# First version of a single-core raw Bass kernel for a Flamingo-style gated block: cross-attention, layernorm, top-1 routing and a gathered mixture-of-experts FFN

A Trainium2 kernel in raw Bass, reviewed for correctness before it was run.

## The reference

~~~python
import numpy as np
import jax
import jax.numpy as jnp
def _softmax(x, axis=-1):
    return jax.nn.softmax(x, axis=axis)
def _gelu(x):
    return jax.nn.gelu(x, approximate=True)
def _silu(x):
    return jax.nn.silu(x)
def _sigmoid(x):
    return jax.nn.sigmoid(x)
def _layernorm(x, axis=-1, eps=1e-05):
    m = jnp.mean(x, axis=axis, keepdims=True)
    v = jnp.var(x, axis=axis, keepdims=True)
    return (x - m) / jnp.sqrt(v + eps)
def _scatter_add(tgt, idx, src, axis=0):
    return tgt.at[idx].add(src)
def _segment_sum(src, seg, n):
    return jax.ops.segment_sum(src, seg, n)
kernel_name = 'mk_flamingo_gated_d1_seqx_r4_bbd7c3'
def setup_inputs(seed: int=0):
    np.random.seed(seed)
    _w = jnp.asarray
    def _rec_inputs():
        import jax
        import jax.numpy as jnp
        _rk = jax.random.key(seed)
        x = 7.22e-05 + 1 * jax.random.normal(jax.random.fold_in(_rk, 1), (8, 256, 256), jnp.float32)
        _lenS = 256 - jax.random.randint(jax.random.fold_in(_rk, 7), (8,), 0, max(1, 256 // 4) + 1, jnp.int32)
        _lenS2 = 120 - jax.random.randint(jax.random.fold_in(_rk, 8), (8,), 0, max(1, 120 // 4) + 1, jnp.int32)
        _ctx_1024P = jax.random.normal(jax.random.fold_in(_rk, 11), (8, 16, 256), jnp.float32)
        _ctx_1024c = jax.random.dirichlet(jax.random.fold_in(_rk, 511), 0.3 * jnp.ones((16,), jnp.float32), (8, 120))
        _ctx_1024t = jnp.einsum('bsk,bkd->bsd', _ctx_1024c, _ctx_1024P)
        _ctx_1024t = _ctx_1024t * jax.lax.rsqrt(jnp.mean(jnp.square(_ctx_1024t)) + 1e-12) * 0.953939
        ctx_1024 = -1.52775e-05 + 0.999936 * (_ctx_1024t + 0.3 * jax.random.normal(jax.random.fold_in(_rk, 611), (8, 120, 256), jnp.float32))
        _g = jax.random.normal(jax.random.fold_in(_rk, 9001), (2, 1), jnp.float32)
        _g = jnp.sign(_g) * jnp.maximum(jnp.abs(_g), 1.0) + (_g == 0) * 1.0
        g_xattn = _g[0]
        g_ffn = _g[1]
        return (x, ctx_1024, g_xattn, g_ffn)
    x, ctx_1024, g_xattn, g_ffn = _rec_inputs()
    def _L0_xattn_setup():
        import jax, jax.numpy as jnp
        import numpy as np
        HIDDEN = 256
        key = jax.random.key(seed)
        ks = jax.random.split(key, 8)
        s = 1.0 / np.sqrt(HIDDEN)
        return {'query': jax.random.normal(ks[0], (8, 256, HIDDEN), dtype=jnp.float32), 'ref': jax.random.normal(ks[1], (8, 1024, HIDDEN), dtype=jnp.float32), 'Wq': jax.random.normal(ks[2], (HIDDEN, HIDDEN), dtype=jnp.float32) * s, 'bq': jax.random.normal(ks[3], (HIDDEN,), dtype=jnp.float32) * s, 'Wk': jax.random.normal(ks[4], (HIDDEN, HIDDEN), dtype=jnp.float32) * s, 'bk': jax.random.normal(ks[5], (HIDDEN,), dtype=jnp.float32) * s, 'Wv': jax.random.normal(ks[6], (HIDDEN, HIDDEN), dtype=jnp.float32) * s, 'bv': jax.random.normal(ks[7], (HIDDEN,), dtype=jnp.float32) * s}
    _L0_xattn_all = _L0_xattn_setup()
    _L0_xattn_in = {k: v for k, v in _L0_xattn_all.items() if k in ('Wq', 'bq', 'Wk', 'bk', 'Wv', 'bv')}
    del _L0_xattn_all
    def _L0_ffn_setup():
        import jax, jax.numpy as jnp
        import numpy as np
        S, B, H, I, E = (128, 2, 256, 704, 8)
        key = jax.random.key(seed)
        ks = jax.random.split(key, 5)
        return {'hidden_states': jax.random.normal(ks[0], (S, B, H), dtype=jnp.float32), 'router_w': jax.random.normal(ks[1], (E, H), dtype=jnp.float32) * 0.02, 'gate_w': jax.random.normal(ks[2], (E, I, H), dtype=jnp.float32) * 0.02, 'up_w': jax.random.normal(ks[3], (E, I, H), dtype=jnp.float32) * 0.02, 'down_w': jax.random.normal(ks[4], (E, H, I), dtype=jnp.float32) * 0.02}
    _L0_ffn_all = _L0_ffn_setup()
    _L0_ffn_in = {k: v for k, v in _L0_ffn_all.items() if k in ('router_w', 'gate_w', 'up_w', 'down_w')}
    del _L0_ffn_all
    return {'x': x, 'ctx_1024': ctx_1024, 'g_xattn': g_xattn, 'g_ffn': g_ffn, 'L0_xattn_Wq': _L0_xattn_in['Wq'], 'L0_xattn_bq': _L0_xattn_in['bq'], 'L0_xattn_Wk': _L0_xattn_in['Wk'], 'L0_xattn_bk': _L0_xattn_in['bk'], 'L0_xattn_Wv': _L0_xattn_in['Wv'], 'L0_xattn_bv': _L0_xattn_in['bv'], 'L0_ffn_router_w': _L0_ffn_in['router_w'], 'L0_ffn_gate_w': _L0_ffn_in['gate_w'], 'L0_ffn_up_w': _L0_ffn_in['up_w'], 'L0_ffn_down_w': _L0_ffn_in['down_w']}
def reference(x, ctx_1024, g_xattn, g_ffn, L0_xattn_Wq, L0_xattn_bq, L0_xattn_Wk, L0_xattn_bk, L0_xattn_Wv, L0_xattn_bv, L0_ffn_router_w, L0_ffn_gate_w, L0_ffn_up_w, L0_ffn_down_w):
    import jax
    import jax.numpy as jnp
    def _L0_xattn_ref(query, ref, Wq, bq, Wk, bk, Wv, bv):
        import jax, jax.numpy as jnp
        import numpy as np
        HIDDEN = 256
        norm_fact = 1.0 / np.sqrt(HIDDEN).astype(np.float32)
        Q = query @ Wq + bq
        K = ref @ Wk + bk
        V = ref @ Wv + bv
        scores = jnp.einsum('bqh,bkh->bqk', Q, K)
        attn = jax.nn.softmax(scores, axis=-1) * norm_fact
        return jnp.einsum('bqk,bkh->bqh', attn, V)
    def _L0_ffn_ref(hidden_states, router_w, gate_w, up_w, down_w):
        import jax, jax.numpy as jnp
        import numpy as np
        S, B, H, I, E = (128, 2, 256, 704, 8)
        router_logits = jnp.einsum('sbh,eh->sbe', hidden_states, router_w)
        routing_indices = jnp.argmax(router_logits, axis=-1)
        out = jnp.zeros_like(hidden_states)
        for e in range(E):
            mask = (routing_indices == e)[..., None]
            xe = jnp.where(mask, hidden_states, 0.0)
            g = jnp.einsum('sbh,ih->sbi', xe, gate_w[e])
            u = jnp.einsum('sbh,ih->sbi', xe, up_w[e])
            ye = jnp.einsum('sbi,hi->sbh', jax.nn.silu(g) * u, down_w[e])
            out = out + jnp.where(mask, ye, 0.0)
        return out
    x = x + jnp.tanh(g_xattn[0]) * _L0_xattn_ref(_layernorm(x, axis=-1), ctx_1024, L0_xattn_Wq, L0_xattn_bq, L0_xattn_Wk, L0_xattn_bk, L0_xattn_Wv, L0_xattn_bv)
    x = x + jnp.tanh(g_ffn[0]) * _L0_ffn_ref(_layernorm(x, axis=-1), L0_ffn_router_w, L0_ffn_gate_w, L0_ffn_up_w, L0_ffn_down_w)
    return x
_drawn_inputs = setup_inputs
def setup_inputs(seed=0):
    import zlib
    import numpy as np
    out = dict(_drawn_inputs(seed))
    spreads = {}
    factors = {'L0_xattn_bq': 7.236, 'L0_xattn_bk': 8.0, 'L0_xattn_bv': 8.0}
    for name, (base, spread) in spreads.items():
        noise = np.random.default_rng([zlib.crc32(name.encode()), seed]).standard_normal(out[name].shape)
        drawn = base * np.exp(spread * noise) if base else spread * noise
        out[name] = jnp.asarray(drawn.astype(out[name].dtype))
    for name, factor in factors.items():
        out[name] = (out[name] * factor).astype(out[name].dtype)
    return out
~~~

## The kernel

A first version; none has passed the check yet.

The kernel folds the query and key projections into one matrix applied to the context. It runs attention over eight batches as a pipeline across PE, ACT and DVE, and stores each residual row with its second layernorm scale and bias to DRAM. Tokens are then sorted by expert into 23 tiles of 128 using one-hot matmuls. Each tile is gathered, run through its expert's resident fp32 weights and scattered to the output. Dead attention buffers are reused for the routing and expert phases so that all weights fit in SBUF.

~~~python
from contextlib import ExitStack
import concourse.bass as bass
from concourse import mybir
F32 = mybir.dt.float32
BF16 = mybir.dt.bfloat16
I32 = mybir.dt.int32
U32 = mybir.dt.uint32
ALU = mybir.AluOpType
ACT = mybir.ActivationFunctionType
AX_X = mybir.AxisListType.X
P = 128
B, S, H = 8, 256, 256
K = 120
N = B * S
E, I = 8, 704
C = H // P
TB = S // P
NTOK = N // P
NT = (N + E - 1 + E * (P - 1)) // P
HALF = I // 2
CI = (I + P - 1) // P
LAST = I - (CI - 1) * P
ROW = H + 2
RING = 4
EPS = 1e-5
MAGIC = 0x5F3759DF
NORM = H ** -0.5
def flamingo_moe(nc, x, ctxT, g_x, g_f, WqT, WkT, Wv, bv, WrT, Wgu, Wd, WdL, out):
    with ExitStack() as stack:
        def sb(name, shape, dt=F32):
            return stack.enter_context(nc.sbuf_tensor(name, shape, dt))
        def sem(name):
            return stack.enter_context(nc.semaphore(name))
        rows = nc.dram_tensor("x1_rows", (N + 1, ROW), F32, kind="Internal").ap()
        wgu = sb("wgu", [P, E, C, 4, HALF])
        wd = sb("wd", [P, E, CI, H])
        ctx_sb = sb("ctx_sb", [P, C, B * K])
        wqT = sb("wqT", [P, C, H + 1])
        wkT = sb("wkT", [P, C, H + 1])
        wv = sb("wv", [P, C, H])
        wrT = sb("wrT", [P, C, E])
        bvb = sb("bvb", [P, H])
        gates = sb("gates", [P, 2])
        tg = sb("tg", [P, 2])
        tgn = sb("tgn", [P, 1])
        ident = sb("ident", [P, P])
        ones_row = sb("ones_row", [1, P])
        tri = sb("tri", [P, P], BF16)
        ones_b = sb("ones_b", [P, P], BF16)
        iota_p = sb("iota_p", [P, 1])
        iota_lo = sb("iota_lo", [P, P])
        iota_hi = sb("iota_hi", [P, NTOK, NT])
        iota_t = sb("iota_t", [P, NTOK, NT])
        iota_e = sb("iota_e", [P, E])
        starts = sb("starts", [P, NT, E])
        zrow = sb("zrow", [1, ROW])
        MT = sb("MT", [P, C, H + 1])
        wqbk = sb("wqbk", [P, C + 1])
        A = sb("A", [P, C, B * K])
        brow = sb("brow", [1, B * K])
        V = sb("V", [K, B, H])
        xin = sb("xin", [P, NTOK, H])
        st1 = sb("st1", [P, NTOK, 6])
        mv1 = sb("mv1", [P, NTOK, 2])
        rs1 = sb("rs1", [P, NTOK])
        nm1 = sb("nm1", [P, NTOK])
        nwt = sb("nwt", [P, 4, NTOK])
        xn = sb("xn", [P, TB, H])
        xnT = sb("xnT", [P, C, S])
        negmax = sb("negmax", [P, TB])
        ssum = sb("ssum", [P, 2, TB])
        prob = sb("prob", [P, TB, K])
        pT = sb("pT", [K, S])
        orow = sb("orow", [P, 2, TB])
        x1 = sb("x1", [P, 2, TB, ROW])
        st2 = sb("st2", [P, TB, 6])
        mv2 = sb("mv2", [P, TB, 2])
        xn2, xn2T = wkT[:, :, 0:H], wv[:]
        top8 = sb("top8", [P, TB, 8])
        idx8 = sb("idx8", [P, TB, 8], U32)
        pick = sb("pick", [P, TB])
        oh = sb("oh", [P, NTOK, E], BF16)
        cum = sb("cum", [P, NTOK + 1, E], BF16)
        cnt = sb("cnt", [P, 5, E])
        cnt_i = sb("cnt_i", [P, 2, E], I32)
        slot = sb("slot", [P, NTOK])
        slot_i = sb("slot_i", [P, 3, NTOK], I32)
        slot_f = sb("slot_f", [P, 2, NTOK])
        tabf = sb("tabf", [P, NT])
        tab2 = sb("tab2", [P, NT])
        table = sb("table", [P, NT], I32)
        exf = sb("exf", [P, NT])
        expert = sb("expert", [P, NT], I32)
        free_x = xin[:].rearrange("p t h -> p (t h)")
        free_a = A[:].rearrange("p c n -> p (c n)")
        def part(room, start, *dims):
            size = 1
            for d in dims:
                size *= d
            names = " ".join("abc"[:len(dims)])
            view = room[:, start:start + size]
            if len(dims) > 1:
                view = view.rearrange(f"p ({names}) -> p {names}", **dict(zip("abc", dims)))
            return view, start + size
        free_c = ctx_sb[:].rearrange("p c n -> p (c n)")
        ohhi, at = part(free_c, 0, NTOK, NT)
        ohlo, _ = part(free_c[:, at:at + NTOK * P // 2].bitcast(BF16), 0, NTOK, P)
        at += NTOK * P // 2
        uv, _ = part(free_c[:, at:at + NTOK * NT].bitcast(BF16), 0, NTOK, 2, NT)
        free_q = wqT[:].rearrange("p c n -> p (c n)")
        past, at = part(free_q, 0, NT, E)
        rk, at = part(free_q, at, NTOK, E)
        xg, at = part(free_x, 0, RING, ROW)
        og, at = part(free_x, at, RING, H)
        xh, at = part(free_x, at, 2, H)
        xhT, at = part(free_x, at, 2, C, P)
        sg, at = part(free_x, at, I)
        hm, at = part(free_a, 0, I)
        hT, at = part(free_a, at, CI, P)
        ps = stack.enter_context(nc.psum_tensor("ps", [P, 8, 512], F32))
        d_x = [sem(f"d_x{i}") for i in range(B)]
        d_wq, d_ctx, d_sm, d_g = sem("d_wq"), sem("d_ctx"), sem("d_sm"), sem("d_g")
        d_w = [sem(f"d_w{e}") for e in range(E)]
        w_ready = sem("w_ready")
        k_pool = sem("k_pool")
        a_tg, v_tg = sem("a_tg"), sem("v_tg")
        t_mt, a_mt = sem("t_mt"), sem("a_mt")
        t_v, v_v = sem("t_v"), sem("v_v")
        t_a, a_a = sem("t_a"), sem("a_a")
        t_br, a_br = sem("t_br"), sem("a_br")
        v_chain = sem("v_chain")
        v_st1 = sem("v_st1")
        a_xn, t_t1, a_xnT = sem("a_xn"), sem("t_t1"), sem("a_xnT")
        t_s, v_max, a_exp = sem("t_s"), sem("v_max"), sem("a_exp")
        t_t2, a_pT, t_pv = sem("t_t2"), sem("a_pT"), sem("t_pv")
        v_x1, d_row = sem("v_x1"), [sem("d_row0"), sem("d_row1")]
        d_zrow = sem("d_zrow")
        a_xn2, t_t3, a_xn2T = sem("a_xn2"), sem("t_t3"), sem("a_xn2T")
        t_lg, v_oh = sem("t_lg"), sem("v_oh")
        t_rk, v_lo, t_tab, v_tab, v_exp = sem("t_rk"), sem("v_lo"), sem("t_tab"), sem("v_tab"), sem("v_exp")
        d_gath = [sem(f"d_gath{r}") for r in range(RING)]
        d_scat = [sem(f"d_scat{r}") for r in range(RING)]
        a_xh, t_tx, a_xhT = sem("a_xh"), sem("t_tx"), sem("a_xhT")
        t_gu, a_sg, v_h = sem("t_gu"), sem("a_sg"), sem("v_h")
        t_th, a_hT, v_hT = sem("t_th"), sem("a_hT"), sem("v_hT")
        t_y, v_out = sem("t_y"), sem("v_out")
        idle = {n: sem(f"idle_{n}") for n in ("pe", "act", "dve", "pool", "sp")}
        def after(eng, name, s, value):
            if isinstance(value, int):
                if value > 0:
                    eng.wait_ge(s, value)
            else:
                eng.wait_ge(s, value)
                eng.sem_inc(idle[name], 1)
        block = stack.enter_context(nc.Block())
        @block.sync
        def _(sp):
            def ap(t, c):
                return t.rearrange("(c p) n -> p c n", c=c)
            sp.dma_start(wkT[:], ap(WkT, C)).then_inc(d_wq, 16)
            sp.dma_start(wqT[:], ap(WqT, C)).then_inc(d_wq, 16)
            sp.dma_start(ctx_sb[:], ap(ctxT, C)).then_inc(d_ctx, 16)
            sp.dma_start(wv[:], ap(Wv, C)).then_inc(d_ctx, 16)
            xv = x.rearrange("b (t p) h -> b p t h", p=P)
            for b in range(B):
                sp.dma_start(xin[:, TB * b:TB * b + TB, :], xv[b]).then_inc(d_x[b], 16)
            for e in range(E):
                sp.dma_start(wgu[:, e].rearrange("p c g n -> p (c g n)"), Wgu[e]).then_inc(d_w[e], 16)
                sp.dma_start(wd[:, e, 0:CI - 1, :].rearrange("p c n -> p (c n)"), Wd[e]).then_inc(d_w[e], 16)
                sp.dma_start(wd[0:LAST, e, CI - 1, :], WdL[e]).then_inc(d_w[e], 16)
            sp.wait_ge(k_pool, 1)
            sp.dma_start(rows[N:N + 1, :], zrow[:]).then_inc(d_zrow, 16)
            rv = rows[0:N].rearrange("(b t p) h -> b p t h", p=P, t=TB)
            def store(i, par):
                after(sp, "sp", v_x1, i + 1)
                sp.dma_start(rv[bass.ds(i, 1)].rearrange("b p t h -> p (b t) h"), x1[:, par]).then_inc(d_row[par], 16)
            store(0, 0)
            store(1, 1)
            with sp.Fori(1, B // 2, 1) as h:
                store(2 * h, 0)
                store(2 * h + 1, 1)
            for e in range(E):
                sp.wait_ge(d_w[e], 48)
                sp.sem_inc(w_ready, 1)
        @block.gpsimd
        def _(pool):
            kinds = [
                lambda: pool.memset(zrow[:], 0.0),
                lambda: pool.memset(ident[:], 0.0),
                lambda: pool.memset(tri[:], 1.0),
                lambda: pool.memset(ones_b[:], 1.0),
                lambda: pool.memset(ones_row[:], 1.0),
                lambda: pool.memset(cum[:, 0, :], 0.0),
            ]
            for make in kinds:
                make().then_inc(k_pool, 1)
            fl = dict(allow_small_or_imprecise_dtypes=True)
            pool.wait_ge(k_pool, 6)
            pool.affine_select(out=ident[:], in_=ident[:], compare_op=ALU.not_equal, fill=1.0, base=0,
                               pattern=[[-1, P]], channel_multiplier=1).then_inc(k_pool, 1)
            pool.affine_select(out=tri[:], in_=tri[:], compare_op=ALU.is_gt, fill=0.0, base=0,
                               pattern=[[1, P]], channel_multiplier=-1).then_inc(k_pool, 1)
            pool.iota(iota_p[:], pattern=[[0, 1]], base=0, channel_multiplier=1, **fl).then_inc(k_pool, 1)
            pool.iota(iota_lo[:], pattern=[[1, P]], base=0, channel_multiplier=0, **fl).then_inc(k_pool, 1)
            pool.iota(iota_e[:], pattern=[[1, E]], base=0, channel_multiplier=0, **fl).then_inc(k_pool, 1)
            pool.iota(iota_hi[:], pattern=[[0, NTOK], [1, NT]], base=0, channel_multiplier=0, **fl).then_inc(k_pool, 1)
            pool.iota(iota_t[:], pattern=[[1, NTOK], [0, NT]], base=-NTOK, channel_multiplier=0, **fl).then_inc(k_pool, 1)
            pool.iota(starts[:], pattern=[[P, NT], [0, E]], base=0, channel_multiplier=0, **fl).then_inc(k_pool, 1)
            for par in range(2):
                pool.wait_ge(d_row[par], 16 * (B // 2))
            pool.wait_ge(d_zrow, 16)
            pool.wait_ge(v_tab, 1)
            idx = table
            def gather(j):
                pool.indirect_dma_start(
                    out=xg[:, j % RING, :], out_offset=None, in_=rows,
                    in_offset=bass.IndirectOffsetOnAxis(ap=idx[:, j:j + 1], axis=0)).then_inc(d_gath[j % RING], 16)
            def scatter(j):
                pool.indirect_dma_start(
                    out=out, out_offset=bass.IndirectOffsetOnAxis(ap=idx[:, j:j + 1], axis=0),
                    in_=og[:, j % RING, :], in_offset=None, bounds_check=N - 1,
                    oob_is_err=False).then_inc(d_scat[j % RING], 16)
            for j in range(RING):
                gather(j)
            for j in range(NT):
                pool.wait_ge(v_out, j + 1)
                if j + RING < NT:
                    gather(j + RING)
                scatter(j)
            for r in range(RING):
                pool.wait_ge(d_scat[r], 16 * len(range(r, NT, RING)))
        @block.scalar
        def _(act):
            act.dma_start(gates[:, 0:1], g_x.to_broadcast([P, 1])).then_inc(d_g, 16)
            act.dma_start(gates[:, 1:2], g_f.to_broadcast([P, 1])).then_inc(d_g, 16)
            act.dma_start(bvb[:], bv.to_broadcast([P, H])).then_inc(d_sm, 16)
            act.dma_start(wrT[:], WrT.rearrange("(c p) n -> p c n", c=C)).then_inc(d_sm, 16)
            act.wait_ge(d_g, 32)
            act.activation(tg[:], gates[:], ACT.Tanh).then_inc(a_tg, 1)
            act.wait_ge(t_mt, 1)
            for m in range(C):
                act.activation(MT[:, m, :], ps[:, 4 + m, 0:H + 1], ACT.Copy).then_inc(a_mt, 1)
            act.activation(wqbk[:, 0:C], ps[:, 4, 300:300 + C], ACT.Copy).then_inc(a_mt, 1)
            act.activation(wqbk[0:1, C:C + 1], ps[0:1, 5, 300:301], ACT.Copy).then_inc(a_mt, 1)
            act.wait_ge(a_mt, C + 2)
            for q in range(4):
                m, n = q // 2, q % 2
                act.wait_ge(t_a, q + 1)
                act.activation(A[:, m, 480 * n:480 * n + 480], ps[:, 4 + q, 0:480], ACT.Identity,
                               bias=wqbk[:, m:m + 1]).then_inc(a_a, 1)
            act.wait_ge(t_br, 1)
            for n in range(2):
                act.activation(brow[:, 480 * n:480 * n + 480], ps[0:1, n, 0:480], ACT.Identity,
                               bias=wqbk[0:1, C:C + 1]).then_inc(a_br, 1)
            def norm1(i):
                after(act, "act", t_t1, i)
                for k in range(TB):
                    t = bass.ds(TB * i + k, 1)
                    ins = act.activation(xn[:, k, :], xin[:, t, :].rearrange("p o h -> p (o h)"), ACT.Identity,
                                         scale=rs1[:, t], bias=nm1[:, t])
                ins.then_inc(a_xn, 1)
            def turned1(i):
                after(act, "act", t_t1, i + 1)
                after(act, "act", t_s, i)
                act.activation(xnT[:].rearrange("p c s -> p (c s)"), ps[:, 0, :], ACT.Copy).then_inc(a_xnT, 1)
            def exps(i, par):
                after(act, "act", v_max, i + 1)
                after(act, "act", t_t2, i)
                for k in range(TB):
                    ins = act.activation(prob[:, k, :], ps[:, 2, K * k:K * k + K], ACT.Exp,
                                         bias=negmax[:, k:k + 1], accum_out=ssum[:, par, k:k + 1])
                ins.then_inc(a_exp, 1)
            def turned2(i):
                after(act, "act", t_t2, i + 1)
                after(act, "act", t_pv, i)
                act.activation(pT[:], ps[0:K, 3, 0:S], ACT.Copy).then_inc(a_pT, 1)
            def norm2(i, par):
                after(act, "act", v_x1, i + 1)
                after(act, "act", t_t3, i)
                for k in range(TB):
                    ins = act.activation(xn2[:, k, :], x1[:, par, k, 0:H], ACT.Identity,
                                         scale=x1[:, par, k, H:H + 1], bias=x1[:, par, k, H + 1:H + 2])
                ins.then_inc(a_xn2, 1)
            def turned3(i):
                after(act, "act", t_t3, i + 1)
                after(act, "act", t_lg, i)
                act.activation(xn2T.rearrange("p c s -> p (c s)"), ps[:, 1, :], ACT.Copy).then_inc(a_xn2T, 1)
            act.wait_ge(v_st1, 1)
            norm1(0)
            turned1(0)
            norm1(1)
            def batch(i, par, first=False, last=False, normed=True):
                exps(i, par)
                if not last:
                    turned1(i + 1)
                if not first:
                    norm2(i - 1, 1 - par)
                turned2(i)
                if not first:
                    turned3(i - 1)
                if normed:
                    norm1(i + 2)
            batch(0, 0, first=True)
            batch(1, 1)
            with act.Fori(1, B // 2 - 1, 1) as h:
                batch(2 * h, 0)
                batch(2 * h + 1, 1)
            batch(B - 2, 0, normed=False)
            batch(B - 1, 1, last=True, normed=False)
            norm2(B - 1, 1)
            turned3(B - 1)
            def gathered(m, q):
                j = 4 * m + 3 + q
                r = (3 + q) % RING
                after(act, "act", d_gath[r], 16 * (m + (3 + q) // RING + 1))
                after(act, "act", t_tx, j - 1)
                act.activation(xh[:, (3 + q) % 2, :], xg[:, r, 0:H], ACT.Identity,
                               scale=xg[:, r, H:H + 1], bias=xg[:, r, H + 1:H + 2]).then_inc(a_xh, 1)
            def turned_x(m, q):
                j = 4 * m + 3 + q
                after(act, "act", t_tx, j + 1)
                after(act, "act", t_gu, 4 * (j - 1))
                act.activation(xhT[:, (3 + q) % 2].rearrange("p c t -> p (c t)"), ps[:, 7, 0:H],
                               ACT.Copy).then_inc(a_xhT, 1)
            def turned_h(m, q):
                j = 4 * m + 3 + q
                after(act, "act", t_th, j + 1)
                after(act, "act", t_y, j)
                act.activation(hT[:, 0:4, :].rearrange("p c t -> p (c t)"), ps[:, 4, :], ACT.Copy).then_inc(a_hT, 1)
            def silus(m, q):
                j = 4 * m + 3 + q
                for half in range(2):
                    after(act, "act", t_gu, 4 * j + 2 * half + 1)
                    after(act, "act", v_h, 2 * (j - 1) + half + 1)
                    act.activation(sg[:, HALF * half:HALF * half + HALF], ps[:, 2 * half, 0:HALF],
                                   ACT.Silu).then_inc(a_sg, 1)
            def tile(m, q, first=False, ahead1=True, ahead2=True):
                if not first:
                    turned_h(m, q - 1)
                if ahead1:
                    turned_x(m, q + 1)
                if ahead2:
                    gathered(m, q + 2)
                silus(m, q)
            gathered(-1, 1)
            turned_x(-1, 1)
            gathered(-1, 2)
            for j in range(3):
                tile(-1, j + 1, first=(j == 0))
            for q in range(4):
                tile(0, q)
            with act.Fori(1, NT // 4 - 1, 1) as m:
                for q in range(4):
                    tile(m, q)
            m = NT // 4 - 1
            for q in range(4):
                tile(m, q, ahead1=(4 * m + 3 + q + 1 < NT), ahead2=(4 * m + 3 + q + 2 < NT))
            turned_h(m, 3)
        @block.tensor
        def _(pe):
            pe.wait_ge(d_wq, 32)
            for m in range(C):
                for c in range(C):
                    pe.matmul(ps[:, 4 + m, 0:H + 1], wkT[:, c, P * m:P * m + P], wqT[:, c, :],
                              start=(c == 0), stop=(c == C - 1))
            for m in range(C):
                for c in range(C):
                    pe.matmul(ps[:, 4, 300 + m:301 + m], wqT[:, c, P * m:P * m + P], wkT[:, c, H:H + 1],
                              start=(c == 0), stop=(c == C - 1))
            for c in range(C):
                last = pe.matmul(ps[0:1, 5, 300:301], wqT[:, c, H:H + 1], wkT[:, c, H:H + 1],
                                 start=(c == 0), stop=(c == C - 1))
            last.then_inc(t_mt, 1)
            pe.wait_ge(d_ctx, 32)
            for b in range(B):
                for c in range(C):
                    last = pe.matmul(ps[0:K, b // 2, H * (b % 2):H * (b % 2) + H], ctx_sb[:, c, K * b:K * b + K],
                                     wv[:, c, :], start=(c == 0), stop=(c == C - 1))
                last.then_inc(t_v, 1)
            pe.wait_ge(a_mt, C + 2)
            for q in range(4):
                m, n = q // 2, q % 2
                for c in range(C):
                    last = pe.matmul(ps[:, 4 + q, 0:480], MT[:, c, P * m:P * m + P], ctx_sb[:, c, 480 * n:480 * n + 480],
                                     start=(c == 0), stop=(c == C - 1))
                last.then_inc(t_a, 1)
            pe.wait_ge(v_v, 4)
            for n in range(2):
                for c in range(C):
                    last = pe.matmul(ps[0:1, n, 0:480], MT[:, c, H:H + 1], ctx_sb[:, c, 480 * n:480 * n + 480],
                                     start=(c == 0), stop=(c == C - 1))
            last.then_inc(t_br, 1)
            pe.wait_ge(k_pool, 14)
            def turn1(i):
                after(pe, "pe", a_xn, i + 1)
                after(pe, "pe", a_xnT, i)
                for k in range(TB):
                    for c in range(C):
                        last = pe.transpose(ps[:, 0, S * c + P * k:S * c + P * k + P],
                                            xn[:, k, P * c:P * c + P], ident[:])
                last.then_inc(t_t1, 1)
            def scores(i):
                after(pe, "pe", a_xnT, i + 1)
                after(pe, "pe", a_exp, i)
                for k in range(TB):
                    for c in range(C):
                        pe.matmul(ps[:, 2, K * k:K * k + K], xnT[:, c, P * k:P * k + P],
                                  A[:, c, bass.ds(K * i, K)], start=(c == 0), stop=False)
                    last = pe.matmul(ps[:, 2, K * k:K * k + K], ones_row[:], brow[:, bass.ds(K * i, K)],
                                     start=False, stop=True)
                last.then_inc(t_s, 1)
            def turn2(i):
                after(pe, "pe", a_exp, i + 1)
                after(pe, "pe", a_pT, i)
                for k in range(TB):
                    last = pe.transpose(ps[0:K, 3, P * k:P * k + P], prob[:, k, :], ident[:])
                last.then_inc(t_t2, 1)
            def values(i):
                after(pe, "pe", a_pT, i + 1)
                after(pe, "pe", v_x1, i)
                for k in range(TB):
                    last = pe.matmul(ps[:, 6, H * k:H * k + H], pT[:, P * k:P * k + P],
                                     V[:, bass.ds(i, 1), :].rearrange("p o h -> p (o h)"), start=True, stop=True)
                last.then_inc(t_pv, 1)
            def turn3(i):
                after(pe, "pe", a_xn2, i + 1)
                after(pe, "pe", a_xn2T, i)
                for k in range(TB):
                    for c in range(C):
                        last = pe.transpose(ps[:, 1, S * c + P * k:S * c + P * k + P],
                                            xn2[:, k, P * c:P * c + P], ident[:])
                last.then_inc(t_t3, 1)
            def logits(i):
                after(pe, "pe", a_xn2T, i + 1)
                after(pe, "pe", v_oh, i)
                for k in range(TB):
                    for c in range(C):
                        last = pe.matmul(ps[:, 7, E * k:E * k + E], xn2T[:, c, P * k:P * k + P], wrT[:, c, :],
                                         start=(c == 0), stop=(c == C - 1))
                last.then_inc(t_lg, 1)
            def batch(i, first=False, last=False):
                scores(i)
                if not last:
                    turn1(i + 1)
                turn2(i)
                if not first:
                    turn3(i - 1)
                values(i)
                if not first:
                    logits(i - 1)
            pe.wait_ge(v_v, B)
            pe.wait_ge(a_a, 4)
            pe.wait_ge(a_br, 2)
            pe.wait_ge(d_sm, 32)
            turn1(0)
            batch(0, first=True)
            batch(1)
            with pe.Fori(1, B // 2 - 1, 1) as h:
                batch(2 * h)
                batch(2 * h + 1)
            batch(B - 2)
            batch(B - 1, last=True)
            turn3(B - 1)
            logits(B - 1)
            pe.wait_ge(v_oh, B)
            flat = "p t e -> p (t e)"
            pe.matmul(ps[:, 0, 0:NTOK * E], tri[:], oh[:].rearrange(flat), start=True, stop=False)
            pe.matmul(ps[:, 0, 0:NTOK * E], ones_b[:], cum[:, 0:NTOK].rearrange(flat), start=False, stop=True)
            pe.matmul(ps[:, 1, 0:E], ones_b[:], cum[:, NTOK, :], start=True, stop=True).then_inc(t_rk, 1)
            pe.wait_ge(v_lo, 1)
            for t in range(NTOK):
                last = pe.matmul(ps[:, 2, 0:2 * NT], ohlo[:, t, :], uv[:, t].rearrange("p a n -> p (a n)"),
                                 start=(t == 0), stop=(t == NTOK - 1))
            last.then_inc(t_tab, 1)
            pe.wait_ge(v_exp, 1)
            def turn_x(m, q):
                j = 4 * m + 3 + q
                after(pe, "pe", a_xh, j + 1)
                after(pe, "pe", a_xhT, j)
                for c in range(C):
                    last = pe.transpose(ps[:, 7, P * c:P * c + P], xh[:, (3 + q) % 2, P * c:P * c + P], ident[:])
                last.then_inc(t_tx, 1)
            def turn_h(m, q):
                j = 4 * m + 3 + q
                after(pe, "pe", v_h, 2 * (j + 1))
                after(pe, "pe", a_hT, j)
                after(pe, "pe", v_hT, j)
                for c in range(CI):
                    rows_ = P if c < CI - 1 else LAST
                    last = pe.transpose(ps[0:rows_, 4 + c // 4, P * (c % 4):P * (c % 4) + P],
                                        hm[:, P * c:P * c + rows_], ident[:])
                last.then_inc(t_th, 1)
            def up(m, q):
                j = 4 * m + 3 + q
                e = pe.value_load(expert[0:1, bass.ds(j, 1)], min_val=0, max_val=E - 1)
                after(pe, "pe", w_ready, e + 1)
                after(pe, "pe", a_xhT, j + 1)
                for g in range(4):
                    for c in range(C):
                        last = pe.matmul(ps[:, g, 0:HALF], xhT[:, (3 + q) % 2, c, :],
                                         wgu[:, bass.ds(e, 1), c, g, :].rearrange("p o n -> p (o n)"),
                                         start=(c == 0), stop=(c == C - 1))
                    last.then_inc(t_gu, 1)
            def down(m, q):
                j = 4 * m + 3 + q
                e = pe.value_load(expert[0:1, bass.ds(j, 1)], min_val=0, max_val=E - 1)
                after(pe, "pe", a_hT, j + 1)
                after(pe, "pe", v_hT, j + 1)
                after(pe, "pe", v_out, j)
                for c in range(CI):
                    rows_ = P if c < CI - 1 else LAST
                    last = pe.matmul(ps[:, 6, 0:H], hT[0:rows_, c, :],
                                     wd[0:rows_, bass.ds(e, 1), c, :].rearrange("p o n -> p (o n)"),
                                     start=(c == 0), stop=(c == CI - 1))
                last.then_inc(t_y, 1)
            def tile(m, q, first=False, ahead=True):
                if not first:
                    turn_h(m, q - 1)
                if ahead:
                    turn_x(m, q + 1)
                up(m, q)
                if not first:
                    down(m, q - 1)
            turn_x(-1, 1)
            for j in range(3):
                tile(-1, j + 1, first=(j == 0))
            for q in range(4):
                tile(0, q)
            with pe.Fori(1, NT // 4 - 1, 1) as m:
                for q in range(4):
                    tile(m, q)
            m = NT // 4 - 1
            for q in range(4):
                tile(m, q, ahead=(4 * m + 3 + q + 1 < NT))
            turn_h(m, 3)
            down(m, 3)
        @block.vector
        def _(dve):
            chained = [0]
            def link(ins):
                chained[0] += 1
                ins.then_inc(v_chain, 1)
                dve.wait_ge(v_chain, chained[0])
            def newton(chain, var, mean, rs, nm, n):
                ve, y, a = nwt[:, 0, 0:n], nwt[:, 1, 0:n], nwt[:, 2, 0:n]
                chain(dve.tensor_scalar(ve, var, EPS, None, ALU.add))
                chain(dve.tensor_scalar(nwt[:, 3, 0:n].bitcast(I32), ve.bitcast(I32), 1, None, ALU.logical_shift_right))
                chain(dve.tensor_scalar(y.bitcast(I32), nwt[:, 3, 0:n].bitcast(I32), -1.0, float(MAGIC), ALU.mult, ALU.add))
                for step in range(3):
                    chain(dve.tensor_tensor(a, y, y, ALU.mult))
                    chain(dve.tensor_tensor(a, a, ve, ALU.mult))
                    chain(dve.tensor_scalar(a, a, -0.5, 1.5, ALU.mult, ALU.add))
                    chain(dve.tensor_tensor(rs if step == 2 else y, a, y, ALU.mult))
                return dve.scalar_tensor_tensor(out=nm, in0=mean, scalar=-1.0, in1=rs, op0=ALU.mult, op1=ALU.mult)
            dve.wait_ge(a_tg, 1)
            dve.tensor_scalar(tgn[:], tg[:, 0:1], NORM, None, ALU.mult).then_inc(v_tg, 1)
            for b in range(B):
                dve.wait_ge(d_x[b], 16)
                for k in range(TB):
                    ins = dve.bn_stats(st1[:, TB * b + k, :], xin[:, TB * b + k, :])
            link(ins)
            for t in range(NTOK):
                ins = dve.bn_aggr(mv1[:, t, :], st1[:, t, :])
            link(ins)
            newton(link, mv1[:, :, 1], mv1[:, :, 0], rs1[:], nm1[:], NTOK).then_inc(v_st1, 1)
            dve.wait_ge(d_sm, 32)
            for b in range(B):
                dve.wait_ge(t_v, b + 1 + (b + 1) % 2)
                dve.tensor_tensor(V[:, b, :], ps[0:K, b // 2, H * (b % 2):H * (b % 2) + H], bvb[0:K, :],
                                  ALU.add).then_inc(v_v, 1)
            per_batch = [None]
            def chain_of(i, base, length):
                n = [0]
                def chain(ins):
                    n[0] += 1
                    ins.then_inc(v_chain, 1)
                    after(dve, "dve", v_chain, base + length * i + n[0])
                return chain, n
            LINKS_M, LINKS_X, LINKS_R = 1, 3 + 15, 6
            LEN = LINKS_M + LINKS_X + LINKS_R
            base = chained[0]
            def maxima(i):
                chain, n = chain_of(i, base, LEN)
                after(dve, "dve", t_s, i + 1)
                chain(dve.tensor_reduce(nwt[:, 3, 0:TB], ps[:, 2, 0:TB * K].rearrange("p (t k) -> p t k", k=K), AX_X, ALU.max))
                after(dve, "dve", a_exp, i)
                dve.tensor_scalar(negmax[:], nwt[:, 3, 0:TB], -1.0, None, ALU.mult).then_inc(v_max, 1)
                assert n[0] == LINKS_M
            return_ = None
            def residual(i, par, off):
                n = [0]
                def chain(ins):
                    n[0] += 1
                    ins.then_inc(v_chain, 1)
                    after(dve, "dve", v_chain, off + n[0])
                after(dve, "dve", a_exp, i + 1)
                chain(dve.reciprocal(orow[:, 0, :], ssum[:, par, :]))
                chain(dve.tensor_scalar(orow[:, 1, :], orow[:, 0, :], tgn[:, 0:1], None, ALU.mult))
                after(dve, "dve", t_pv, i + 1)
                after(dve, "dve", d_row[par], 8 * (i - par))
                for k in range(TB):
                    t = bass.ds(TB * i + k, 1)
                    ins = dve.scalar_tensor_tensor(
                        out=x1[:, par, k, 0:H], in0=ps[:, 6, H * k:H * k + H], scalar=orow[:, 1, k:k + 1],
                        in1=xin[:, t, :].rearrange("p o h -> p (o h)"), op0=ALU.mult, op1=ALU.add)
                chain(ins)
                for k in range(TB):
                    ins = dve.bn_stats(st2[:, k, :], x1[:, par, k, 0:H])
                chain(ins)
                for k in range(TB):
                    ins = dve.bn_aggr(mv2[:, k, :], st2[:, k, :])
                chain(ins)
                newton(chain, mv2[:, :, 1], mv2[:, :, 0], x1[:, par, :, H], x1[:, par, :, H + 1], TB).then_inc(v_x1, 1)
                return n[0]
            def route(i, off):
                n = [0]
                def chain(ins):
                    n[0] += 1
                    ins.then_inc(v_chain, 1)
                    after(dve, "dve", v_chain, off + n[0])
                after(dve, "dve", t_lg, i + 1)
                for k in range(TB):
                    ins = dve.max(top8[:, k, :], ps[:, 7, E * k:E * k + E])
                chain(ins)
                for k in range(TB):
                    ins = dve.max_index(idx8[:, k, :], top8[:, k, :], ps[:, 7, E * k:E * k + E])
                chain(ins)
                chain(dve.tensor_copy(pick[:], idx8[:, :, 0]))
                for k in range(TB):
                    ins = dve.tensor_scalar(oh[:, bass.ds(TB * i + k, 1), :].rearrange("p o e -> p (o e)"), iota_e[:],
                                            pick[:, k:k + 1], None, ALU.is_equal)
                chain(ins)
                for k in range(TB):
                    ins = dve.tensor_tensor(cum[:, bass.ds(TB * i + k + 1, 1), :], cum[:, bass.ds(TB * i + k, 1), :],
                                            oh[:, bass.ds(TB * i + k, 1), :], ALU.add)
                    if k < TB - 1:
                        chain(ins)
                ins.then_inc(v_oh, 1)
                return n[0]
            LX = 2 + 3 + 2 + 1 + 3 * 4
            LR = 4 + TB - 1
            LEN = 1 + LX + LR
            def batch(i, par, first=False):
                start = base + LEN * i - LX - LR
                n = [0]
                after(dve, "dve", t_s, i + 1)
                dve.tensor_reduce(nwt[:, 3, NTOK - TB:NTOK], ps[:, 2, 0:TB * K].rearrange("p (t k) -> p t k", k=K),
                                  AX_X, ALU.max).then_inc(v_chain, 1)
                if first:
                    start = base
                after(dve, "dve", v_chain, start + 1)
                after(dve, "dve", a_exp, i)
                dve.tensor_scalar(negmax[:], nwt[:, 3, NTOK - TB:NTOK], -1.0, None, ALU.mult).then_inc(v_max, 1)
                if not first:
                    assert residual(i - 1, 1 - par, start + 1) == LX
                    assert route(i - 1, start + 1 + LX) == LR
            dve.wait_ge(k_pool, 14)
            batch(0, 0, first=True)
            batch(1, 1)
            with dve.Fori(1, B // 2, 1) as h:
                batch(2 * h, 0)
                batch(2 * h + 1, 1)
            done = base + LEN * (B - 1) + 1
            residual(B - 1, 1, done)
            route(B - 1, done + LX)
            chained[0] = done + LX + LR
            dve.wait_ge(t_rk, 1)
            n_of, padded, ends, offs = cnt[:, 0, :], cnt[:, 1, :], cnt[:, 2, :], cnt[:, 3, :]
            link(dve.tensor_scalar(n_of, ps[:, 1, 0:E], 1.0, float(P - 1), ALU.max, ALU.add))
            link(dve.tensor_copy(cnt_i[:, 0, :], n_of))
            link(dve.tensor_scalar(cnt_i[:, 1, :], cnt_i[:, 0, :], 7, 7, ALU.logical_shift_right, ALU.logical_shift_left))
            link(dve.tensor_copy(padded, cnt_i[:, 1, :]))
            link(dve.memset(cnt[:, 4, :], 0.0))
            link(dve.tensor_tensor_scan(ends, padded, cnt[:, 4, :], 0.0, ALU.add, ALU.add))
            link(dve.tensor_tensor(offs, ends, padded, ALU.subtract))
            link(dve.tensor_tensor(rk[:], ps[:, 0, 0:NTOK * E].rearrange("p (t e) -> p t e", e=E),
                                   cnt[:, 3:4, :].to_broadcast([P, NTOK, E]), ALU.add))
            link(dve.tensor_tensor(rk[:], rk[:], oh[:], ALU.mult))
            link(dve.tensor_reduce(slot[:], rk[:], AX_X, ALU.add))
            link(dve.tensor_copy(slot_i[:, 0, :], slot[:]))
            dve.tensor_scalar(slot_i[:, 1, :], slot_i[:, 0, :], P - 1, None, ALU.bitwise_and)
            link(dve.tensor_scalar(slot_i[:, 2, :], slot_i[:, 0, :], 7, None, ALU.logical_shift_right))
            link(dve.tensor_copy(slot_f[:], slot_i[:, 1:3, :]))
            for t in range(NTOK):
                dve.tensor_scalar(ohlo[:, t, :], iota_lo[:], slot_f[:, 0, t:t + 1], None, ALU.is_equal)
            link(dve.tensor_tensor(ohhi[:], iota_hi[:], slot_f[:, 1, :].unsqueeze(2).to_broadcast([P, NTOK, NT]), ALU.is_equal))
            dve.tensor_tensor(uv[:, :, 0, :], ohhi[:], iota_t[:], ALU.mult)
            dve.tensor_scalar(uv[:, :, 1, :], ohhi[:], iota_p[:, 0:1], None, ALU.mult).then_inc(v_lo, 1)
            link(dve.tensor_tensor(past[:], starts[:], cnt[:, 2:3, :].to_broadcast([P, NT, E]), ALU.is_ge))
            link(dve.tensor_reduce(exf[:], past[:], AX_X, ALU.add))
            dve.tensor_scalar(expert[:], exf[:], float(E - 1), None, ALU.min).then_inc(v_exp, 1)
            dve.wait_ge(t_tab, 1)
            link(dve.tensor_scalar(tabf[:], ps[:, 2, 0:NT], float(P), float(N), ALU.mult, ALU.add))
            link(dve.tensor_tensor(tab2[:], tabf[:], ps[:, 2, NT:2 * NT], ALU.add))
            dve.tensor_copy(table[:], tab2[:]).then_inc(v_tab, 1)
            def turned_h(m, q):
                j = 4 * m + 3 + q
                after(dve, "dve", t_th, j + 1)
                after(dve, "dve", t_y, j)
                dve.tensor_copy(hT[:, 4, :], ps[:, 5, 0:P])
                dve.tensor_copy(hT[0:LAST, 5, :], ps[0:LAST, 5, P:2 * P]).then_inc(v_hT, 1)
            def gated(m, q):
                j = 4 * m + 3 + q
                for half in range(2):
                    after(dve, "dve", a_sg, 2 * j + half + 1)
                    after(dve, "dve", t_gu, 4 * j + 2 * half + 2)
                    after(dve, "dve", t_th, j)
                    n = slice(HALF * half, HALF * half + HALF)
                    dve.tensor_tensor(hm[:, n], sg[:, n], ps[:, 2 * half + 1, 0:HALF], ALU.mult).then_inc(v_h, 1)
            def finish(m, q):
                j = 4 * m + 3 + q
                r = (3 + q) % RING
                after(dve, "dve", t_y, j + 1)
                after(dve, "dve", d_scat[r], 16 * (m + (3 + q) // RING))
                dve.scalar_tensor_tensor(out=og[:, r, :], in0=ps[:, 6, 0:H], scalar=tg[:, 1:2], in1=xg[:, r, 0:H],
                                         op0=ALU.mult, op1=ALU.add).then_inc(v_out, 1)
            def tile(m, q, first=False):
                if not first:
                    turned_h(m, q - 1)
                gated(m, q)
                if not first:
                    finish(m, q - 1)
            for j in range(3):
                tile(-1, j + 1, first=(j == 0))
            for q in range(4):
                tile(0, q)
            with dve.Fori(1, NT // 4, 1) as m:
                for q in range(4):
                    tile(m, q)
            m = NT // 4 - 1
            turned_h(m, 3)
            finish(m, 3)
def kernel(x, ctx_1024, g_xattn, g_ffn, L0_xattn_Wq, L0_xattn_bq, L0_xattn_Wk, L0_xattn_bk, L0_xattn_Wv,
           L0_xattn_bv, L0_ffn_router_w, L0_ffn_gate_w, L0_ffn_up_w, L0_ffn_down_w):
    import numpy as np
    import concourse.bacc as bacc
    from concourse.bass_utils import run_bass_kernel_spmd
    def arr(a):
        return np.ascontiguousarray(a)
    gate, up, down = (np.asarray(a) for a in (L0_ffn_gate_w, L0_ffn_up_w, L0_ffn_down_w))
    gu = np.stack([gate.reshape(E, 2, HALF, C, P), up.reshape(E, 2, HALF, C, P)], axis=2)
    gu = gu.transpose(0, 5, 4, 1, 2, 3).reshape(E, P, C * 4 * HALF)
    dT = down.transpose(0, 2, 1)
    cut = (CI - 1) * P
    arrays = {
        "x": x, "ctxT": np.asarray(ctx_1024).reshape(B * K, H).T,
        "g_x": np.asarray(g_xattn).reshape(1, 1), "g_f": np.asarray(g_ffn).reshape(1, 1),
        "WqT": np.concatenate([np.asarray(L0_xattn_Wq).T, np.asarray(L0_xattn_bq).reshape(H, 1)], axis=1),
        "WkT": np.concatenate([np.asarray(L0_xattn_Wk).T, np.asarray(L0_xattn_bk).reshape(H, 1)], axis=1),
        "Wv": L0_xattn_Wv, "bv": np.asarray(L0_xattn_bv).reshape(1, H),
        "WrT": np.asarray(L0_ffn_router_w).T, "Wgu": gu,
        "Wd": dT[:, :cut].reshape(E, CI - 1, P, H).transpose(0, 2, 1, 3).reshape(E, P, (CI - 1) * H),
        "WdL": dT[:, cut:],
    }
    arrays = {f"in_{k}": arr(a) for k, a in arrays.items()}
    nc = bacc.Bacc("TRN2", target_bir_lowering=False, num_devices=1)
    args = [nc.dram_tensor(k, a.shape, mybir.dt.from_np(a.dtype), kind="ExternalInput").ap() for k, a in arrays.items()]
    out = nc.dram_tensor("out", (N, H), F32, kind="ExternalOutput").ap()
    flamingo_moe(nc, *args, out)
    r = run_bass_kernel_spmd(nc, [arrays], core_ids=[0])
    return r.results[0]["out"].reshape(B, S, H)
~~~

## The check

The check is the build for the chip, then a run in the instruction-level simulator with its race detector on. The run must end, and the outputs must be finite and agree with the reference within bounds. The ways it can end:

A. it passes
B. a data race: two accesses to the same memory (SBUF, PSUM or DRAM) that nothing orders, a PSUM bank conflict among them
C. a semaphore race: a wait that different increments can meet, or an increment or clear that is not ordered with a wait and can change what the wait sees
D. deadlock or hang: instructions wait on each other for ever, whether the build finds the cycle, the simulator stops, or the run times out
E. NaN or inf turns up in an output or on the way
F. wrong values: finite, but they differ from the reference by more than the check allows
G. a read of memory that was never written or still holds another tile's data, or an access out of bounds
H. the build refuses the kernel: no space, an operand or instruction that the hardware rules do not allow, or a check of the builder such as low-precision accumulation
I. the chip stops the program with an error

## The review, before the run

**SBUF space.** `wgu` takes 90112 bytes per partition, `wd` 49152, `xin` 16384, `V` 8192, and `ctx_sb` and `A` 7680 each. The whole list comes to about 212,100 bytes, or about 212,480 if each tensor is rounded to 32 bytes. The Trainium skill's SBUF page leaves about 208 KiB (212,992) after the descriptor scratch. It fits with a few hundred bytes to spare; 64-byte rounding would not fit. PSUM is exactly eight banks.

**Aliases.**
- `xg`, `og`, `xh`, `xhT` and `sg` need 3784 of the 4096 floats in `xin`. The first write follows `pool.wait_ge(v_tab, 1)`, after the last residual and the last `norm1`.
- `hm` and `hT` need 1472 of the 1920 floats in `A`, whose last reader is `scores(7)`.
- `ohhi`, `ohlo` and `uv` need 1760 of 1920 in `ctx_sb`; `past` and `rk` need 312 of 514 in `wqT`. PE finished with both before the batches began.
- `xn2` over `wkT` and `xn2T` over `wv` are written only after `t_mt` and `t_t3`.

**DVE chain counts.** The opening links give `base` = 17. `residual` chains 20 operations (`LX`) and `route` chains 5 (`LR`), so `LEN` is 26. Batch 0 ends at base+1. Batch 1 starts at base+26−25 = base+1 and ends at base+27. Batch 2 starts at base+52−25 = base+27. After batch 7 the value is base+183, which equals `done`. The max scratch uses columns 14 and 15 of `nwt`, clear of the two-column Newton work.

**Attention banks.**
- Bank 0 is guarded by `a_xnT`, bank 1 by `a_xn2T`, bank 3 by `a_pT`, bank 6 by `v_x1` and bank 7 by `v_oh`.
- Bank 2 is read by DVE and then by ACT. `v_max` separates the two reads, and `a_exp` guards the next write.
- During setup, `b + 1 + (b + 1) % 2` makes DVE wait for both halves of a bank. `v_v` ≥ 4 frees banks 0 and 1 for `brow`.
- Later `start` flags in a bank clear bits, not data, and no two groups are open together.

**Double buffers.** `x1[:, par]` waits on `8 * (i - par)`, which is 16 per earlier store of that parity. ACT's read of it precedes the `a_exp` value that DVE waits for. Only one store per `d_row` semaphore is ever in flight.

**Expert loop.** NT = 3071 // 128 = 23. The trips cover j = 0–2, 3–6, 7–18 and 19–22 on PE and ACT; DVE's loop runs m = 1..4 to the same end. `turn_h(j-1)` waits for `v_h` ≥ 2j before `up(j)` overwrites banks 0–3, which covers ACT's reads through `a_sg`. `up(0)` reaches bank 2 after the table reads through `v_tab`, `d_gath` and `a_xhT`. The gather ring advances on `v_out`; `og` waits on `16 * (j // 4)`. Following the waits round PE, ACT, DVE and Pool for one steady tile finds no cycle.

**Routing.** `tri` gives an exclusive prefix and `cum` the earlier token tiles. Empty slots give 128·0 + 2048, the zero row, which the scatter drops by `bounds_check=N - 1`. All bf16 values are integers of at most 128, hence exact.

**Uninitialised reads.** `hT[64:, 5]` and `wd[64:, e, 5]` are never read. All 258 columns of `x1` are written before the store, and row N comes from `zrow`.

**Numerics.** Three Newton steps follow the bit guess. NORM is folded into `tgn`. The gate/up order in `gu` matches banks 2·half and 2·half+1.

**Least trusted.** First is the SBUF margin. Next is the size-one merge in `wgu[:, bass.ds(e, 1), c, g, :].rearrange("p o n -> p (o n)")`, where the step of `o` is not 352. Last are the several unordered scatters into `out`, which are disjoint only through the table's values. None of these is an error in the code as written.

Chances: A 0.57, B 0.10, C 0.03, D 0.06, E 0.02, F 0.06, G 0.03, H 0.12, I 0.01

Forecast: A

## The result

The version passed the check.

## Why

The pass is the only run shown. No earlier try and no run with a part left out is printed, so the reasons below come from the code. Each slip named is not run.

**Same-engine chains on DVE.** Dependent steps wait on `v_chain` against a computed total. `base` is 17 and `LEN` is 26 (1 + `LX` 20 + `LR` 5). Batch i first waits for base + 26i − 25 + 1, which for i = 1 is base + 2: the maxima of batches 0 and 1 and nothing later. Batch 7 ends at base + 183, equal to `done`. The asserts on `LX` and `LR` pin the lengths. A total one too high would stall DVE; one too low would let a step read before its producer finished.

**The running count across batches.** The last `cum` update raises `v_oh`, not `v_chain`, and the next `route` reads that column. One path runs through PE: `logits(i)` has `after(pe, "pe", v_oh, i)`, and `route` has `after(dve, "dve", t_lg, i + 1)`. DVE's own order gives a second path: the next batch's maximum is issued after the update, and its `v_chain` increment is awaited before the next `route`. The kernel relies elsewhere too on a later DVE increment covering earlier DVE work, as where only the last `bn_stats` of a loop raises `v_chain`. The logits bank also has a second path: `logits(i)` follows `norm2(i)`, which waits for `v_x1` ≥ i + 1, and DVE raises that after its awaited reads in `route(i - 1)`. So the PE wait on `v_oh` is not shown to be needed for either.

**`x1` reuse.** The store is covered by `after(dve, "dve", d_row[par], 8 * (i - par))`, which is 16 per earlier store of that parity. The other reader, `norm2(i-2)` on ACT, stands before `exps(i)` in ACT's order, and `residual` waits for `a_exp` ≥ i + 1.

**Expert weights.** SP waits for each `d_w[e]` at 48, all three loads, in order of e before each increment of `w_ready`. So `after(pe, "pe", w_ready, e + 1)` means that experts 0 to e are resident. One shared DMA counter for all experts would not have that meaning.

**Expert banks.**
- `turn_h(j-1)` waits for `v_h` ≥ 2j and stands before `up(j)`, so banks 0 to 3 are read out first. Those products needed `a_sg`, which covers ACT's reads.
- `hm` is guarded by `t_th`, `hT` by `t_y`, and `sg` by `v_h`.
- `xh` and `xhT` alternate with the parity of j and wait on `t_tx` and `t_gu`.

**Gather and scatter rings.** Each slot has its own semaphore. `gather(j + RING)` follows `v_out` ≥ j + 1. `og` waits for 16·(j // 4), since `m + (3 + q) // RING` equals j // 4. The scatters that can be in flight together are not ordered among themselves; their rows are disjoint because every token has one slot. Padding holds 2048, which `bounds_check=N - 1` drops.

**Tile count.** The sum of max(n, 1) + 127 over eight experts is at most 3071, so 23 tiles suffice. PE and ACT cover 0–2, 3–6, 7–18 and 19–22. DVE's loop bound `NT // 4` carries m to 4, the same end.

**Numerics.** The routing values in bf16 are small integers and exact. The Newton seed is not exact: the Trainium skill's VectorE page says integer operands are converted to fp32 and are exact only below 2^24, and `MAGIC` is far above that. The rounding is of the order of 64 units in the bit pattern, small against the guess's own error of a few percent, and three steps remove both.

**Not settled.** The pass shows that the tensors fit, not how many bytes are left. It does not show what `eng.sem_inc(idle[name], 1)` after each register-valued wait is needed for. Nor does it show how far the output lies inside the bounds, or whether other inputs would meet closer router ties.

## On a chip

The Trainium skill's page on ScalarE reports that `exp` is a table fit measured up to 165 ULP off. Nothing shown says whether the simulator evaluates `Exp`, `Silu` and `Tanh` from the same tables, so the error on a chip, and any router choice near a tie, is not run. Nothing shown measures the kernel's speed either.

## The review in hindsight

The forecast of A was right. What decided it was counting instead of trusting. The `v_chain` totals were carried from `base` to base+183 and matched to `done`, the four rooms cut up for later phases were sized against their host tensors, and the expert trips were listed to tile 22 on PE, ACT and DVE.

There are three gaps in the argument, none of which changed the outcome. "Following the waits round PE, ACT, DVE and Pool for one steady tile finds no cycle" is stated without the steps, so a reader cannot check it. The handover of `cum` between batches, whose last update never touches `v_chain`, is not mentioned; it holds through `v_oh` and `t_lg`, and also through DVE's own order ahead of the next awaited maximum. "Three Newton steps follow the bit guess" passes over the fp32 rounding of `MAGIC`.

The three places named as least trusted did not fail. For the size-one merge with a runtime index, the build accepted the view and the values came out right. For the scatters, disjoint rows sufficed under the race detector.

## What to carry to other kernels

When waits use running totals worked out by formula, compute the total for the first batch, the first loop trip and the last batch, and match it to the next phase's starting value. For each result whose increment goes to a different semaphore from the rest of its chain, find the wait, on the same engine or through another, that orders its next reader. When dead buffers are reused, compare sizes in elements and name the last reader on every engine; in this kernel each such check closed, and the version passed.
